# A change to a kernel

A Trainium2 kernel in raw Bass. Each change is traced through the code before it is run; then its result is given, and at the end why.

## The inputs

From the reference program:

~~~python
kernel_name = 'mk_adaln_d2_jaxref_r8_52d71f'
~~~

The reference program's inputs, by name, type and shape:

~~~text
L0_attn_x: float32 [4, 512, 256]
L0_attn_wq: float32 [256, 256]
L0_attn_bq: float32 [256]
L0_attn_wk: float32 [256, 64]
L0_attn_bk: float32 [64]
L0_attn_wv: float32 [256, 64]
L0_attn_bv: float32 [64]
L0_attn_wo: float32 [256, 256]
L0_attn_bo: float32 [256]
L0_attn_q_norm_scale: float32 [16]
L0_attn_k_norm_scale: float32 [16]
L0_ffn_weight: float32 [256, 256]
L0_ffn_scale_weight: float32 [256]
L0_ffn_bias: float32 [256]
L0_c: float32 [4, 256]
L0_wmod: float32 [256, 1536]
L1_attn_slope_rate: float32 [16, 1, 1]
L1_attn_w_qkv: float32 [6144, 256]
L1_attn_w_gate: float32 [2048, 256]
L1_attn_w_out: float32 [256, 2048]
L1_attn_norm_w: float32 [2048]
L1_ffn_gate_w: float32 [8, 256]
L1_ffn_w1: float32 [8, 256, 352]
L1_ffn_w2: float32 [8, 176, 256]
L1_ffn_sw1: float32 [176, 256]
L1_ffn_sw2: float32 [176, 256]
L1_ffn_sw3: float32 [256, 176]
L1_c: float32 [4, 256]
L1_wmod: float32 [256, 1536]
~~~

## The kernel

This version passes the check below. Parts that the changes do not touch are left out, as marked.

~~~python
from contextlib import ExitStack
import numpy as np
import concourse.bass as bass
from concourse import mybir
F32 = mybir.dt.float32
F32R = mybir.dt.float32r
F16 = mybir.dt.float16
BF16 = mybir.dt.bfloat16
U32 = mybir.dt.uint32
I32 = mybir.dt.int32
ALU = mybir.AluOpType
ACT = mybir.ActivationFunctionType
AX = mybir.AxisListType
P = 128
# ... lines 15 to 28 left out
PAIRS = H1 // 2
UNITS = 2 * B
E, I = 8, 176
FE = E * I
FA = FE + I
FT = -(-FA // P)
TE = FE // P
WF = 2 * KT * P + D
IH = I // 2
WX = KT * 2 * I + 2 * D
# ... lines 39 to 43 left out
class Names:
    def __init__(self, nc, ctx, stage):
        self.nc, self.ctx, self.stage = nc, ctx, stage
    def sb(self, name, shape, dt):
        return self.ctx.enter_context(self.nc.sbuf_tensor(f"{self.stage}_{name}", shape, dt))
    def psum(self):
        return self.ctx.enter_context(self.nc.psum_tensor(f"{self.stage}_psum", [P, 8, 512], F32))
    def sem(self, name):
        return self.nc.alloc_semaphore(f"{self.stage}_{name}")
    def sems(self, name, n):
        return [self.sem(f"{name}{k}") for k in range(n)]
def at(i, size=1):
    return slice(i, i + size) if isinstance(i, int) else bass.ds(i, size)
# ... lines 57 to 69 left out
def front_order():
# ... lines 71 to 89 left out
    order = ([("L stats", 0), ("L rstd", 0)] + decays(0, 5) + [("mod", 0), ("mod copy", 0), ("L norm", 0), ("cast",),
             ("xt", 0)] + decays(5, 7) + [("pj", 0, 0)] + decays(7, 8) + [("pj", 0, 1), ("mod", 1), ("sq", 0), ("std", 0),
             ("rms", 0), ("krot", 0), ("kt", 0), ("rp", 0), ("qt", 0, 0), ("mod", 2), ("mod copy", 1), ("va", 0),
             ("rp", 1), ("mod copy", 2)] + scores(0)[:2] + [("rp", 2)] + scores(0)[2:] + [("mod", 3)] + decays(8, 10)
             + [("mod copy", 3)])
# ... lines 95 to 101 left out
        for which in INTERLEAVE:
# ... lines 103 to 166 left out
class Carried:
    def __init__(self, t):
        half = t["yacc"][:, 0:2, :].rearrange("p t n -> p (t n)").bitcast(F16)
        self.wo = half[:, 0:KT * D].rearrange("p (k n) -> p k n", k=KT)
        self.bias, self.ones_row = half[:, KT * D:KT * D + D], half[:, KT * D + D:KT * D + D + P]
# ... lines 172 to 175 left out
class LastPost:
# ... lines 177 to 202 left out
    def scalar_aot(self, nc, act):
        act.wait_ge(self.ao_turned, 1)
        nc.scalar.copy(self.left.aot, self.ps[:, self.bank, :].bitcast(F16)[:, 0:KT * S].rearrange("p (k n) -> p k n", k=KT)
# ... lines 206 to 276 left out
    def scalar_ht(self, nc, act, i):
# ... lines 278 to 289 left out
        nc.scalar.copy(self.t["h_parts"][:, 0, :, b * S:], self.ht[:, :, :]).then_inc(self.high_done, 1)
    def lower(self, eng, engine, i):
        hp, cols = self.t["h_parts"], slice((B - 1) * S, B * S)
        eng.wait_ge(self.high_done, i + 1)
        engine.tensor_tensor(hp[:, 1, :, cols], self.ht[:, :, :], hp[:, 0, :, cols].bitcast(F32), ALU.subtract
# ... lines 295 to 304 left out
def front_stage(nc, t, d):
# ... lines 306 to 318 left out
    with ExitStack() as ctx:
# ... lines 320 to 360 left out
        wraw = t["wraw"][:, :].rearrange("p (k n) -> p k n", k=KT)
# ... lines 362 to 377 left out
        decays = ([t["wraw"][:, i * S:(i + 1) * S] for i in range(4)]
                  + [t["yacc"][:, TB + 2 * i:TB + 2 * i + 2, :].rearrange("p t n -> p (t n)") for i in range(6)])
        slot_full = n.sems("slot_full", SLOTS)
        cond_loaded, slope_loaded, x_loaded = n.sem("cond_loaded"), n.sem("slope_loaded"), n.sems("x_loaded", B)
        wmod_loaded, wqkv_loaded, wo_loaded = n.sems("wmod_loaded", 4), n.sem("wqkv_loaded"), n.sem("wo_loaded")
        bias_loaded, tables_loaded, ffn_loaded = n.sem("bias_loaded"), n.sem("tables_loaded"), n.sem("ffn_loaded")
        next_loaded, kt_loaded, stored = n.sem("next_loaded"), n.sems("kt_loaded", G0), n.sem("stored")
# ... lines 385 to 395 left out
        w_scaled, w_high, w_ready = n.sem("w_scaled"), n.sem("w_high"), n.sem("w_ready")
# ... lines 397 to 417 left out
        def filled(eng, ev):
            m = place[ev]
            eng.wait_ge(slot_full[m % SLOTS], m // SLOTS + 1)
        def emptied(eng, ev):
            eng.wait_ge(freed[ev[0]], number[ev])
        MODS = ((0, (0, 1)), (0, (2, 3, 4, 5)), (1, (0, 1, 2)), (1, (3, 4, 5)))
# ... lines 424 to 428 left out
        with nc.Block() as block:
            @block.sync
            def _(sp):
# ... lines 432 to 469 left out
                sp.dma_start(t["wraw"][:, :].rearrange("p (k n) -> p k n", k=KT), d["w1p"][0]).then_inc(next_loaded, 16)
# ... lines 471 to 474 left out
            def _(pe):
                for ev in order:
# ... lines 477 to 482 left out
                    if kind == "mod":
                        l, parts = MODS[ev[1]]
# ... lines 485 to 489 left out
                        for i, c in enumerate(parts):
# ... lines 491 to 496 left out
                    elif kind == "gb":
                        pe.wait_ge(ones_ready, 1)
                        pe.wait_ge(diag_ready, ev[1] + 1)
                        for half in range(2):
                            for part in range(2):
                                last = nc.tensor.matmul(out[:, half, :], ones[:, :], diag[:, part, half, :],
# ... lines 503 to 614 left out
            def _(act):
# ... lines 616 to 619 left out
                for ev in order:
# ... lines 621 to 627 left out
                    elif kind == "cast":
                        act.wait_ge(wqkv_loaded, 16)
                        nc.scalar.copy(wqkv[:, :, :], wqkv32).then_inc(wqkv_cast, 1)
                        act.wait_ge(bias_loaded, 16)
                        act.wait_ge(bias_zeroed, 1)
                        nc.scalar.copy(bias[0:1, :], bias32).then_inc(bias_cast, 1)
                    elif kind == "gb":
# ... lines 635 to 639 left out
                        nc.scalar.copy(t["gate"][:, ev[1]].rearrange("p (c b) n -> p c (b n)", c=2), banks(ev)
                                       ).then_inc(gates_copied, 1)
                        if ev[1] == 0:
                            act.wait_ge(ones_set, 1)
                            act.wait_ge(wo_loaded, 16)
                            nc.scalar.copy(wo[:, :, :], wo32).then_inc(wo_cast, 1)
                    elif kind == "w0":
                        act.wait_ge(next_loaded, 16)
                        nc.scalar.copy(w0[:, 0], wraw[:, :, 0:2 * P]).then_inc(w0_high, 1)
                    elif kind == "w ffn":
                        act.wait_ge(w_scaled, 1)
                        nc.scalar.copy(wp[:, 0], wffn).then_inc(w_high, 1)
                    elif kind == "diag" and ev[1] == 0:
                        act.wait_ge(ones_set, 1)
                        nc.scalar.copy(ones[:, :], ones32[:, :]).then_inc(ones_ready, 1)
# ... lines 655 to 668 left out
                    elif kind == "pj":
# ... lines 670 to 676 left out
                        nc.scalar.copy(qkv[:, 2 * i:2 * i + 2, :], banks(ev)[:, :, 0:QKV0]).then_inc(qkv_done, 1)
# ... lines 678 to 686 left out
                    elif kind == "kt":
# ... lines 688 to 692 left out
                        nc.scalar.copy(kall[:, b % 2, :], banks16(ev)[:, 0:S]).then_inc(kt_done, 1)
                    elif kind == "qt":
                        filled(act, ev)
                        nc.scalar.copy(qt[:, ev[2], :], banks16(ev)[:, 0:S]).then_inc(qt_done, 1)
                    elif kind == "q2":
                        filled(act, ev)
                        nc.scalar.copy(qt2[:, ev[1] % G0, :], banks16(ev)[:, 0:S]).then_inc(qt2_done, 1)
# ... lines 700 to 706 left out
                    elif kind == "at":
# ... lines 708 to 711 left out
                        nc.scalar.copy(aot[:, :, :], banks16(ev)[:, 0:KT * S].rearrange("p (k n) -> p k n", k=KT)
                                       ).then_inc(aot_done, 1)
                    elif kind == "ta":
# ... lines 715 to 721 left out
                        nc.scalar.copy(hp[:, 0, :, b * S:(b + 1) * S], ht[:, :, :]).then_inc(a_high, 1)
                    elif kind == "tb":
# ... lines 724 to 730 left out
                        nc.scalar.copy(hp[:, 0, :, b * S:(b + 1) * S], ht[:, :, :]).then_inc(b_high, 1)
            @block.vector
            def _(dve):
# ... lines 734 to 762 left out
                def columns(l):
# ... lines 764 to 776 left out
                    nc.vector.tensor_tensor(gpart[:, 1, 2 * l:2 * l + 2], gb, gpart[:, 0, 2 * l:2 * l + 2].bitcast(F32),
                                            ALU.subtract).then_inc(gate_parts, 1)
                for ev in order:
                    kind = ev[0]
                    if kind == "mod copy":
                        l, parts = MODS[ev[1]]
                        ev = ("mod", ev[1])
                        filled(dve, ev)
                        nc.vector.tensor_copy(t["mod"][:, l, parts[0]:parts[-1] + 1].rearrange("p c k b -> p (c k b)"),
                                              banks(ev)[:, 0, 0:len(parts) * KT * B]).then_inc(mod_copied, 1)
                        dve.wait_ge(mod_copied, ev[1] + 1)
                        for c in parts:
# ... lines 789 to 793 left out
                    elif kind == "w0":
                        dve.wait_ge(w0_high, 1)
                        nc.vector.tensor_tensor(w0[:, 1], wraw[:, :, 0:2 * P], w0[:, 0].bitcast(F32), ALU.subtract
                                                ).then_inc(w0_ready, 1)
                    elif kind == "w ffn":
# ... lines 799 to 801 left out
                        dve.wait_ge(w_high, 1)
                        nc.vector.tensor_tensor(wp[:, 1], wffn, wp[:, 0].bitcast(F32), ALU.subtract).then_inc(w_ready, 1)
# ... lines 804 to 843 left out
                    elif ev == ("krot", 0):
# ... lines 845 to 853 left out
                        nc.vector.tensor_tensor(own[:, :, :, 0:hd], rc_[:, :, H0:NH, 0:hd], rs_[:, :, H0:NH, hd:D0],
                                                ALU.subtract).then_inc(k_roped, 1)
                        nc.vector.tensor_tensor(own[:, :, :, hd:D0], rc_[:, :, H0:NH, hd:D0], rs_[:, :, H0:NH, 0:hd],
                                                ALU.add).then_inc(k_roped, 1)
                    elif kind == "rp":
# ... lines 859 to 869 left out
                        nc.vector.tensor_tensor(q[:, :, :, 0:hd], rc_[:, :, heads, 0:hd], rs_[:, :, heads, hd:D0], ALU.subtract)
# ... lines 871 to 880 left out
                    elif kind == "rope":
# ... lines 882 to 887 left out
                        nc.vector.tensor_tensor(q[:, :, :, 0:hd], rc_[:, :, 0:H0, 0:hd], rs_[:, :, 0:H0, hd:D0], ALU.subtract)
# ... lines 889 to 933 left out
                    elif kind in ("A low", "B low"):
# ... lines 935 to 938 left out
                        nc.vector.tensor_tensor(hp[:, 1, :, cols], ht[:, :, :], hp[:, 0, :, cols].bitcast(F32),
                                                ALU.subtract).then_inc(low, 1)
            @block.gpsimd
            def _(pool):
# ... lines 943 to 974 left out
                for ev in order:
# ... lines 976 to 1021 left out
                    elif kind == "krot" and ev[1]:
# ... lines 1023 to 1032 left out
                        nc.gpsimd.tensor_tensor(own[:, :, :, 0:hd], rc_[:, :, H0:NH, 0:hd], rs_[:, :, H0:NH, hd:D0],
                                                ALU.subtract).then_inc(k_roped, 1)
# ... lines 1035 to 1068 left out
def expert_raw(t):
    return t["wraw"][:, 0:2 * WF].rearrange("p (i n) -> p i n", i=2)
class LateNorm:
# ... lines 1072 to 1127 left out
    def vector_norm(self, nc, dve, n, b):
        dve.wait_ge(self.rstd_done, n + 1)
        for tt in range(TB):
            last = nc.vector.tensor_scalar(self.t["yacc"][:, b * TB + tt, :], self.t["x"][:, b * TB + tt, :],
                                           self.mv[:, tt, 0:1], self.rstd[:, tt:tt + 1], ALU.subtract, ALU.mult)
# ... lines 1133 to 1145 left out
    def scalar_high(self, nc, act, n, b):
        act.wait_ge(self.ht_done, n * KT + KT)
        nc.scalar.copy(self.t["h_parts"][:, 0, :, b * S:(b + 1) * S], self.ht[:, :, :]).then_inc(self.high_done, 1)
    def vector_low(self, nc, dve, n, b):
# ... lines 1150 to 1152 left out
        nc.vector.tensor_tensor(hp[:, 1, :, cols], self.ht[:, :, :], hp[:, 0, :, cols].bitcast(F32),
                                ALU.subtract).then_inc(self.low_done, 1)
# ... lines 1155 to 1162 left out
def attention1_stage(nc, t, d):
# ... lines 1164 to 1175 left out
    with ExitStack() as ctx:
        n = Names(nc, ctx, "attn1")
        wraw = t["wraw"][:, :].rearrange("p (k n) -> p k n", k=KT)
# ... lines 1179 to 1204 left out
        ring_full = n.sems("ring_full", RING)
        w_loaded, wo_loaded, mask_loaded = n.sem("w_loaded"), n.sem("wo_loaded"), n.sems("mask_loaded", 2)
        w_hi, w_ready = n.sems("w_hi", 3), n.sems("w_ready", 3)
        norm_loaded, norm_halved = n.sem("norm_loaded"), n.sem("norm_halved")
        wo_scaled, wo_hi, wo_ready = n.sem("wo_scaled"), n.sem("wo_hi"), n.sem("wo_ready")
        q_silu, q_hi, q_ready = n.sem("q_silu"), n.sem("q_hi"), n.sem("q_ready")
        k_silu, k_hi, k_ready = n.sem("k_silu"), n.sem("k_hi"), n.sem("k_ready")
        v_silu, v_hi, v_ready = n.sem("v_silu"), n.sem("v_hi"), n.sem("v_ready")
        gate_done = n.sem("gate_done")
        p_masked, p_hi, p_ready = n.sem("p_masked"), n.sem("p_hi"), n.sem("p_ready")
        o_full, gated, y_hi, y_ready = n.sem("o_full"), n.sem("gated"), n.sem("y_hi"), n.sem("y_ready")
        squared, summed = n.sem("squared"), n.sem("summed")
# ... lines 1217 to 1222 stand in the diff
            m = place[task]
            if task in first_tasks:
                return
            i = ring_tasks.index(task) - RING
            missing = 1 if isinstance(it, int) and it == PAIRS - 1 and i >= 0 and ring_tasks[i] in unmade else 0
            made_before = 1 if m % RING < AHEAD else 0
            eng.wait_ge(ring_full[m % RING], it * turns + (m // RING + 1 - missing - made_before))
        def emptied(eng, task, it):
            kind, u = task[0], task[1]
            if kind == "s":
                eng.wait_ge(p_masked, it * (UNITS * NB) + (u * NB + task[2] + 1))
            elif kind == "v":
                eng.wait_ge(v_silu, it * (2 * B) + (u + task[2] + 1))
            elif kind == "g":
                eng.wait_ge(gate_done, it * UNITS + (u + 1))
            else:
                eng.wait_ge({"q": q_silu, "k": k_silu}[kind], it * UNITS + (u + 2))
# ... lines 1240 to 1245 stand in the diff
            body(0, True, False)
            with eng.Fori(1, PAIRS - 1) as it:
                body(it, False, False)
            body(PAIRS - 1, False, True)
        with nc.Block() as block:
            @block.sync
            def _(sp):
                sp.dma_start(normw[:, :], d["norm_w"]).then_inc(norm_loaded, 16)
                for h in range(2):
                    sp.dma_start(mask[:, h, :], t["decay_dram"][h]).then_inc(mask_loaded[h], 16)
                sp.dma_start(woraw[:, :, :], d["wout"][0]).then_inc(wo_loaded, 16)
                sp.wait_ge(empty_set, 4)
                zeros = empty[:, :].unsqueeze(1).to_broadcast([P, B * TB, ROW - 1])
                ends = no_token[:, :].rearrange("p (e i) -> p e i", e=E)
                region = t["rows_dram"].rearrange("(e i p) n -> e p i n", e=E, p=P)
                sp.dma_start(region[E - 1, :, :, 0:ROW - 1], zeros).then_inc(emptied_rows, 16)
# ... lines 1262 to 1271 stand in the diff
                    sp.dma_start(woraw[:, :, :], d["wout"][bass.ds(it + 1, 1)].rearrange("a p k n -> (a p) k n")
                                 ).then_inc(wo_loaded, 16)
                    for h in range(2):
                        sp.wait_ge(p_masked, it * (UNITS * NB) + (UNITS - 1 + h) * NB)
                        sp.dma_start(mask[:, h, :], t["decay_dram"][bass.ds(it * 2 + (2 + h), 1)].rearrange(
# ... lines 1277 to 1282 stand in the diff
                sp.wait_ge(emptied_rows, 2 * 16 * E)
            @block.tensor
            def _(pe):
                def project(task, it):
                    kind, u = task[0], task[1]
                    unit = u + 1 if kind in "qk" else u
                    pair, unit = it + unit // UNITS, unit % UNITS
# ... lines 1290 to 1315 left out
                def output(task):
                    i = task[2]
                    for half in range(2):
                        tt = 2 * i + half
                        for m, (h, (a, c)) in enumerate([(h, tc) for h in range(2) for tc in TERMS]):
                            last = nc.tensor.matmul(ps[:, Y_BANK + i, half * D:(half + 1) * D],
# ... lines 1322 to 1409 left out
                for j in range(NB):
                    values(j, UNITS - 1, PAIRS - 1)
                pe.wait_ge(y_added, PAIRS * 2 * B - 2)
                for h in range(2):
                    pe.wait_ge(y_ready, PAIRS * UNITS - 1 + h)
                    for i in range(2):
                        for half in range(2):
                            tt = 2 * i + half
                            for m, (a, c) in enumerate(TERMS):
                                last = nc.tensor.matmul(ps[:, Y_BANK + i, half * D:(half + 1) * D],
                                                        yp[:, a, h, tt * P:(tt + 1) * P], wop[:, c, h, :],
                                                        start=(h == 0 and half == 0 and m == 0),
                                                        stop=(h == 1 and half == 1 and m == 2))
                        if h == 1:
                            last.then_inc(y_full, 1)
                pe.wait_ge(summed, PAIRS * UNITS)
# ... lines 1426 to 1435 left out
            def _(act):
                def split_weights(part, it):
                    if not isinstance(it, int) or it:
                        act.wait_ge(w_loaded, it * 16)
                    nc.scalar.copy(wp[:, 0, :, PART[part]], wraw[:, :, PART[part]]).then_inc(w_hi[part], 1)
                def silu_split(task, which, unit, it):
# ... lines 1442 to 1448 left out
                    nc.scalar.copy(qkp[:, (unit + 1) % 2, 0, which, :], qk[:, which, :]).then_inc(hi_sem, 1)
# ... lines 1450 to 1454 left out
                def values_of(i, u, it):
# ... lines 1456 to 1463 left out
                    nc.scalar.copy(vp[:, b % 2, 0, 2 * i:2 * i + 2, :], v[:, 2 * i:2 * i + 2, :]).then_inc(v_hi, 1)
                def scores_hi(u, j, it):
# ... lines 1466 to 1469 left out
                    nc.scalar.copy(pp[:, u % 2, 0, cols], p[:, cols]).then_inc(p_hi, 1)
                def finish_unit(u, it):
                    h = u % 2
                    act.wait_ge(gated, it * UNITS + (u + 1))
                    if h == 0 and late(it, u, 2):
                        act.wait_ge(y_full, it * (2 * B) + u)
                    nc.scalar.copy(yp[:, 0, h, :], y[:, h, :]).then_inc(y_hi, 1)
# ... lines 1477 to 1482 stand in the diff
                silu_split(("q", -1), 0, -1, 0)
                split_weights(0, 0)
                split_weights(2, 0)
                def body(it, first, last_pair):
                    for u in range(UNITS):
                        more = not (last_pair and u == UNITS - 1)
                        scores_hi(u, 0, it)
# ... lines 1490 to 1509 left out
                        if last_pair and u == TURN_AT + 1:
                            late_norm.scalar_high(nc, act, 0, 0)
                        if first and u == 3:
                            post.scalar_norm(nc, act, 1)
                        if u % 2 == 0:
                            values_of(0, u, it)
                        scores_hi(u, 3, it)
# ... lines 1517 to 1522 stand in the diff
                            if first:
                                act.wait_ge(post.ff_made, 1)
                            else:
                                act.wait_ge(y_full, it * (2 * B))
                            act.wait_ge(wo_scaled, it * 2 + 2)
                            nc.scalar.copy(wop[:, 0], woraw[:, :, :]).then_inc(wo_hi, 1)
                        if last_pair and u == NORM_AT:
# ... lines 1530 to 1534 left out
                act.wait_ge(raw_loaded, 48)
                nc.scalar.copy(t["rwp"][:, 0], t["rw"][:, :, :]).then_inc(rw_high, 1)
                for u in (UNITS - 2, UNITS - 1):
                    finish_unit(u, PAIRS - 1)
                act.wait_ge(routed, 1)
            @block.vector
            def _(dve):
                def low(out, whole, high, ready):
                    nc.vector.tensor_tensor(out, whole, high.bitcast(F32), ALU.subtract).then_inc(ready, 1)
# ... lines 1544 to 1574 left out
                def weights_low(part, it):
                    dve.wait_ge(w_hi[part], it + 1)
                    low(wp[:, 1, :, PART[part]], wraw[:, :, PART[part]], wp[:, 0, :, PART[part]], w_ready[part])
# ... lines 1578 to 1652 left out
                y_low(UNITS - 2, PAIRS - 1)
                for i in range(2):
                    add_output(UNITS - 1, i, PAIRS - 1)
                gate_unit(UNITS - 1, PAIRS - 1)
                y_low(UNITS - 1, PAIRS - 1)
# ... lines 1658 to 1661 left out
                for i in range(2):
                    add_output(UNITS + 1, i, PAIRS - 1)
                late_norm.vector_norm(nc, dve, 1, 1)
            @block.gpsimd
            def _(pool):
# ... lines 1667 to 1672 left out
                def weights_low(part, it):
                    pool.wait_ge(w_hi[part], it + 1)
                    nc.gpsimd.tensor_tensor(wp[:, 1, :, PART[part]], wraw[:, :, PART[part]],
                                            wp[:, 0, :, PART[part]].bitcast(F32), ALU.subtract).then_inc(w_ready[part], 1)
                def sum_unit(u, it):
                    b, h = (u % UNITS) // 2, u % 2
                    pool.wait_ge(squared, it * UNITS + (u + 1))
                    if h == 1:
# ... lines 1681 to 1686 stand in the diff
                for part in (1, 0, 2):
                    weights_low(part, 0)
                post.pool_rstd(nc, pool, 0)
                def body(it, first, last_pair):
                    for u in range(UNITS):
                        if first and u == 1:
                            nc.gpsimd.memset(yacc[:, NT - TB:NT, :], 0.0).then_inc(zeroed, 1)
                            nc.gpsimd.memset(ssq[:, S:2 * S], 0.0).then_inc(sums_zeroed, 1)
                            post.pool_biased(nc, pool)
                        if first and u == 3:
                            post.pool_rstd(nc, pool, 1)
                            nc.gpsimd.memset(ssq[:, 3 * S:4 * S], 0.0).then_inc(sums_zeroed, 1)
                            pool.wait_ge(sums_zeroed, 4)
                        if late(it, u, 2):
                            if first and u == 2:
                                pool.wait_ge(sums_zeroed, 3)
# ... lines 1703 to 1708 stand in the diff
                                                    ALU.subtract).then_inc(wo_ready, 1)
                        if last_pair and u == NORM_AT:
                            late_norm.pool_rms(nc, pool, 0, 0)
                            late_norm.pool_update(nc, pool, 0, 0)
                        if last_pair and u == TURN_AT - 1:
                            late_norm.pool_rstd(nc, pool, 0)
                        if last_pair and u == NEXT_AT:
# ... lines 1716 to 1719 left out
                for u in (UNITS - 2, UNITS - 1):
                    sum_unit(u, PAIRS - 1)
                late_norm.pool_rstd(nc, pool, 1)
class Router:
# ... lines 1724 to 1746 left out
        self.weight, self.to = n.sb("weight", [P, RING1], F32), n.sb("to", [P, RING1], I32)
# ... lines 1748 to 1780 left out
    def scalar_logits(self, nc, act, b, bank, logits_t):
        if b:
            act.wait_ge(self.logits_t_made, b)
        nc.scalar.copy(logits_t, bank[0:E, :]).then_inc(self.logits_t_done, 1)
# ... lines 1785 to 1793 left out
    def vector_choose(self, nc, dve, b, bank):
# ... lines 1795 to 1804 left out
        nc.vector.tensor_tensor(self.lead[:, :], self.best[:, :, 0], self.best[:, :, 1], ALU.subtract).then_inc(self.lead_done, 1)
# ... lines 1806 to 1893 left out
class JointNorm:
# ... lines 1895 to 1972 left out
    def scalar_high(self, nc, act, b):
        act.wait_ge(self.ht_done, b * KT)
        nc.scalar.copy(self.t["h_parts"][:, 0, :, b * S:(b + 1) * S], self.ht[:, :, :]).then_inc(self.high_done, 1)
    def vector_low(self, nc, dve, b):
# ... lines 1977 to 1979 left out
        nc.vector.tensor_tensor(hp[:, 1, :, cols], self.ht[:, :, :], hp[:, 0, :, cols].bitcast(F32),
                                ALU.subtract).then_inc(self.low_done, 1)
def experts_stage(nc, t, d):
    x, hh = t["x"], t["h_parts"]
    raw = t["wraw"]
    FS = FT - TE
    G_BANK, U_BANK, T_BANK, Y_BANK, R_BANK, ROUTE_BANK = 0, 1, 2, 4, 6, 7
    with ExitStack() as ctx:
        n = Names(nc, ctx, "experts")
# ... lines 1989 to 1995 stand in the diff
        rows_out = n.sb("rows_out", [P, 2, TB, ROW], F32)
        hidp = n.sb("hidp", [P, 2, 2, S], F32R)
        logits_t = raw[0:E, FS * WF:FS * WF + S]
        ps = t["psum"]
        norm = JointNorm(n, t, ps)
        route = Router(n, raw[:, WX:WX + SLOTS1 * E], raw[:, FS * WF:])
        spare = t["gate"][:, 0:2].rearrange("p l b n -> p (l b n)")
        hid = spare[:, 0:2 * S].rearrange("p (r n) -> p r n", r=2)
        upd = spare[:, 2 * S:4 * S].rearrange("p (t n) -> p t n", t=TB)
        sg = t["yacc"][:, 0:TB, :].rearrange("p t n -> p (t n)").rearrange("p (r n) -> p r n", r=2)
        rowt = t["yacc"][:, TB:, :].rearrange("p t n -> p (t n)")[:, 0:RING1 * ROW].rearrange("p (r n) -> p r n", r=RING1)
        result = raw[:, 0:RING1 * D].rearrange("p (r n) -> p r n", r=RING1)
        results = wx[:, :, :, :].rearrange("p a e n -> p (a e n)")[:, 0:2 * NT * D].bitcast(F32).rearrange(
# ... lines 2009 to 2019 stand in the diff
        upd_done, x_added = n.sem("upd_done"), n.sem("x_added")
        rows_made, rows_read, scattered = n.sem("rows_made"), n.sem("rows_read"), n.sems("scattered", 2)
        row_full, y_sent = n.sems("row_full", RING1), n.sems("y_sent", RING1)
        turned, t_high, t_low, h_made, t_silu, t_hid = (
            n.sem(s) for s in ("turned", "t_high", "t_low", "h_made", "t_silu", "t_hid"))
        hid_turned, ht_high, ht_low, y_made, y_scaled = (
            n.sem(s) for s in ("hid_turned", "ht_high", "ht_low", "y_made", "y_scaled"))
        results_in, pair_made = n.sems("results_in", len(PARTS)), n.sem("pair_made")
        y_sum, y_gated, x_final, stored = n.sem("y_sum"), n.sem("y_gated"), n.sem("x_final"), n.sem("stored")
        def bank(i):
# ... lines 2030 to 2037 stand in the diff
            return hh[0:IH, part, :, S + j % 2 * P:S + (j % 2 + 1) * P]
        def rows(b):
            return slice(b * TB, (b + 1) * TB)
        def free_rows(eng, b):
            if b >= 2:
                eng.wait_ge(scattered[b % 2], b // 2 * 2 * TB * 16)
        with nc.Block() as block:
# ... lines 2045 to 2055 stand in the diff
                    sp.wait_ge(scattered[c], B * TB * 16)
                for j in range(TILES):
                    r = j % RING1
                    if j >= RING1:
                        sp.wait_ge(turned, j - RING1 + 1)
                        sp.wait_ge(route.addressed, j - RING1 + 1)
                    at_block = sp.value_load(route.block_i[0:1, j:j + 1], min_val=0, max_val=E * B * TB - 1)
                    sp.dma_start(rowt[:, r, :], rows_dram[bass.ds(at_block, 1)].rearrange("a p n -> (a p) n")
# ... lines 2064 to 2076 left out
            def _(pe):
# ... lines 2078 to 2093 left out
                def gates(c):
                    b, f = c // FS, c % FS
                    if b == 0:
                        pe.wait_ge(s_low, f + 1)
# ... lines 2098 to 2104 left out
                def ups(c):
# ... lines 2106 to 2109 left out
                    hidden(1, U_BANK, c % FS, c // FS, u_made)
                def down(c):
                    b, f = c // FS, c % FS
# ... lines 2113 to 2115 left out
                    for tt in range(TB):
                        for m, (a, w) in enumerate(TERMS):
                            last = nc.tensor.matmul(ps[:, Y_BANK + tt // 2, tt % 2 * D:(tt % 2 + 1) * D],
                                                    hidp[:, c % 2, a, tt * P:(tt + 1) * P], wsh(w, f)[:, 2 * KT * P:WF],
                                                    start=(f == 0 and m == 0 and tt % 2 == 0),
                                                    stop=(f == FS - 1 and m == 2 and tt % 2 == 1 and b < B - 1))
                    last.then_inc(down_done, 1)
                def token_rows(b, half):
                    if b == 0 and half == 0:
                        pe.wait_ge(ident_ready, 1)
                    else:
                        pe.wait_ge(rows_read, 2 * b + half)
                    if b:
                        pe.wait_ge(norm.low_done, b)
                    for i in range(2):
                        tt = b * TB + half * 2 + i
# ... lines 2132 to 2167 left out
                token_rows(3, 1)
                rank(3)
                gates(4)
                route.tensor_count(nc, pe, bank(ROUTE_BANK))
                ups(4)
                down(2)
                gates(5)
                down(3)
# ... lines 2176 to 2183 stand in the diff
                    pe.wait_ge(row_full[j % RING1], (j // RING1 + 1) * 16)
                    if j >= 2:
                        pe.wait_ge(t_low, j - 1)
                    for k in range(KT):
                        last = nc.tensor.transpose(ps[:, j % 2, k * P:(k + 1) * P], rowt[:, j % RING1, k * P:(k + 1) * P],
                                                   t["ident"][:, :])
                    last.then_inc(turned, 1)
                def expert_of(j):
# ... lines 2192 to 2194 left out
                def hidden_of(j, e):
# ... lines 2196 to 2198 left out
                    for m, (k, (a, c)) in enumerate([(k, tc) for k in range(KT) for tc in TERMS]):
                        last = nc.tensor.matmul(ps[:, 2 + j % 2, 0:2 * I], turned_rows(j, a)[:, k, :],
                                                wx[:, c, bass.ds(e, 1), k * 2 * I:(k + 1) * 2 * I].rearrange("p e n -> p (e n)"),
# ... lines 2202 to 2211 left out
                def down_of(j, e):
# ... lines 2213 to 2215 left out
                    for m, (i, (a, c)) in enumerate([(i, tc) for i in range(2) for tc in TERMS]):
                        col = KT * 2 * I + i * D
                        last = nc.tensor.matmul(ps[:, 6 + j % 2, 0:D], turned_hidden(j, a)[:, i, :],
                                                wx[0:IH, c, bass.ds(e, 1), col:col + D].rearrange("p e n -> p (e n)"),
# ... lines 2220 to 2243 left out
                for half in range(2):
                    for c in range(2):
                        tt = (B - 1) * TB + 2 * half
                        last = nc.tensor.matmul(bank(Y_BANK + half), t["ident"][:, :],
                                                results[:, c, tt:tt + 2, :].rearrange("p t n -> p (t n)"),
                                                start=False, stop=(c == 1))
                    last.then_inc(pair_made, 1)
            @block.scalar
# ... lines 2252 to 2260 stand in the diff
                    act.wait_ge(g_made, c + 1)
                    if c >= 2:
                        act.wait_ge(hid_done, c - 1)
                    nc.scalar.activation(sg[:, c % 2, :], bank(G_BANK), ACT.Silu).then_inc(silu_done, 1)
                def high(c):
                    act.wait_ge(hid_done, c + 1)
                    if c >= 2:
                        act.wait_ge(down_done, c - 1)
                    nc.scalar.copy(hidp[:, c % 2, 0, :], hid[:, c % 2, :]).then_inc(hid_high, 1)
                def take_rows(b, half):
                    act.wait_ge(rows_made, 2 * b + half + 1)
                    free_rows(act, b)
                    nc.scalar.copy(rows_out[:, b % 2, 2 * half:2 * half + 2, 0:D],
# ... lines 2274 to 2280 left out
                def norm_high(b):
                    norm.scalar_high(nc, act, b)
                nc.scalar.copy(identr[:, :], t["ident"][:, :]).then_inc(ident_ready, 1)
                shared_high(0)
                copy_logits(0)
                shared_high(1)
                norm_ht(1)
# ... lines 2288 to 2294 stand in the diff
                take_rows(1, 0)
                take_rows(1, 1)
                high(0)
# ... lines 2298 to 2304 stand in the diff
                norm_rows(3)
                silu(2)
                copy_logits(2)
# ... lines 2308 to 2331 stand in the diff
                    if j < TILES:
                        act.wait_ge(turned, j + 1)
                        if j == 0:
                            act.wait_ge(down_done, LATE)
                        if j >= 2:
                            act.wait_ge(h_made, j - 1)
                        nc.scalar.copy(turned_rows(j, 0), bank(j % 2)[:, 0:D].rearrange("p (k n) -> p k n", k=KT)
# ... lines 2339 to 2348 left out
                    if 0 <= j < TILES:
# ... lines 2350 to 2352 left out
                        nc.scalar.copy(turned_hidden(j, 0), ps[0:IH, 4 + j % 2, 0:2 * P].rearrange("p (k n) -> p k n", k=2)
                                       ).then_inc(ht_high, 1)
                    j = s - 3
                    if j >= 0:
                        r = j % RING1
                        act.wait_ge(y_made, j + 1)
                        act.wait_ge(route.addressed, j + 1)
# ... lines 2360 to 2366 stand in the diff
                                             scale=route.weight[:, r:r + 1]).then_inc(y_scaled, 1)
                act.wait_ge(t_hid, TILES)
                silu(LATE)
                silu(LATE + 1)
                high(LATE)
                high(LATE + 1)
            @block.vector
            def _(dve):
                def shared_low(f):
# ... lines 2376 to 2385 stand in the diff
                    if c >= 2:
                        dve.wait_ge(hid_low, c - 1)
                    nc.vector.tensor_tensor(hid[:, c % 2, :], bank(U_BANK), sg[:, c % 2, :], ALU.mult).then_inc(hid_done, 1)
                def lower(c):
                    dve.wait_ge(hid_high, c + 1)
                    nc.vector.tensor_tensor(hidp[:, c % 2, 1, :], hid[:, c % 2, :], hidp[:, c % 2, 0, :].bitcast(F32),
                                            ALU.subtract).then_inc(hid_low, 1)
                def output(b):
                    dve.wait_ge(down_done, (b + 1) * FS)
# ... lines 2395 to 2438 left out
                norm_shift(2)
                choose(1)
                stats(3)
                meta(1)
                slots(1)
                hide(1)
                lower(0)
# ... lines 2446 to 2477 stand in the diff
                    if j < TILES:
                        dve.wait_ge(t_high, j + 1)
                        nc.vector.tensor_tensor(turned_rows(j, 1), bank(j % 2)[:, 0:D].rearrange("p (k n) -> p k n", k=KT),
                                                turned_rows(j, 0).bitcast(F32), ALU.subtract).then_inc(t_low, 1)
                    j = s - 1
                    if 0 <= j < TILES:
                        dve.wait_ge(t_silu, j + 1)
# ... lines 2485 to 2494 left out
                    if 0 <= j < TILES:
                        dve.wait_ge(ht_high, j + 1)
                        nc.vector.tensor_tensor(turned_hidden(j, 1), ps[0:IH, 4 + j % 2, 0:2 * P].rearrange(
                            "p (k n) -> p k n", k=2), turned_hidden(j, 0).bitcast(F32), ALU.subtract).then_inc(ht_low, 1)
# ... lines 2499 to 2513 left out
                for half in range(2):
                    part = slice((B - 1) * TB + 2 * half, (B - 1) * TB + 2 * half + 2)
                    dve.wait_ge(pair_made, half + 1)
                    nc.vector.tensor_tensor(upd[:, 2 * half:2 * half + 2, :],
                                            ps[:, Y_BANK + half, :].rearrange("p (t n) -> p t n", t=2),
                                            t["gate"][:, 3, B - 1:B, :].to_broadcast([P, 2, D]), ALU.mult).then_inc(y_gated, 1)
                    dve.wait_ge(y_gated, 5 + half)
                    nc.vector.tensor_tensor(x[:, part, :], x[:, part, :], upd[:, 2 * half:2 * half + 2, :], ALU.add
                                            ).then_inc(x_final, 1)
            @block.gpsimd
            def _(pool):
                def scatter(b, half):
                    pool.wait_ge(route.slot_done, b + 1)
                    pool.wait_ge(route.meta_set, b + 1)
                    pool.wait_ge(rows_read, 2 * b + half + 1)
                    for tt in (2 * half, 2 * half + 1):
                        for c in range(2):
                            nc.gpsimd.indirect_dma_start(
                                t["rows_dram"], bass.IndirectOffsetOnAxis(ap=route.slot[:, b, c, tt:tt + 1], axis=0),
# ... lines 2533 to 2546 left out
                for j in range(TILES):
                    r = j % RING1
                    pool.wait_ge(y_scaled, j + 1)
                    nc.gpsimd.indirect_dma_start(
                        t["y_dram"], bass.IndirectOffsetOnAxis(ap=route.to[:, r:r + 1], axis=0),
                        result[:, r, :], None).then_inc(y_sent[r], 16)
ALL_STAGES = [front_stage, attention1_stage, experts_stage]
def build(nc, ins, out):
    d = dram_views(ins)
    with ExitStack() as ctx:
        n = Names(nc, ctx, "all")
        t = {
# ... lines 2559 to 2567 left out
            "yacc": n.sb("yacc", [P, NT, D], F32),
            "rms": n.sb("rms", [P, NT], F32),
            "ones1": n.sb("ones1", [P, 1], F32),
            "wraw": n.sb("wraw", [P, KT * 8 * P], F32),
            "rw": n.sb("rw", [P, KT, E], F32),
            "wop": n.sb("wop", [P, 2, KT, D], F32R),
            "psum": n.psum(),
            "rwp": n.sb("rwp", [P, 2, KT, E], F32R),
# ... lines 2576 to 2581 stand in the diff
            before = nc.snapshot_sems()
            stage(nc, t, d)
            if stage is not ALL_STAGES[-1]:
                nc.clear_and_free_semaphores(nc.allocated_since(before))
                nc.all_engine_barrier()
def dram_views(ins):
    return {
        "x": ins["x"],
# ... lines 2590 to 2606 left out
        "wx": ins["wx"],
    }
def laid_out(i):
# ... lines 2610 to 2634 left out
    for p in range(PAIRS):
# ... lines 2636 to 2639 left out
    r["wout"] = np.ascontiguousarray(a["L1_attn_w_out"].T.reshape(PAIRS, 2, P, D).transpose(0, 2, 1, 3))
# ... lines 2641 to 2654 left out
    r["wx"] = np.ascontiguousarray(np.concatenate([w1, w2.reshape(E, P, 2 * D)], 2))
    return r
def kernel(**inputs):
# ... lines 2658 to 2661 left out
    ins = {k: nc.dram_tensor(f"in_{k}", v.shape, mybir.dt.from_np(v.dtype), kind="ExternalInput").ap()
           for k, v in arrays.items()}
    out = nc.dram_tensor("out", (P, NT, D), F32, kind="ExternalOutput").ap()
# ... lines 2665 to 2667 left out
~~~

## The check

Each version is built for the chip and then run in the instruction-level simulator with its race detector on. The run must end, and the outputs must be finite and agree with the reference within bounds. A version can fail by a data race, a semaphore race, a deadlock, NaN or inf, wrong values, a read of memory that it has not written, or a refusal by the build. The simulator fills memory that was never written with NaN and refuses most reads of bytes that still belong to an earlier tile.

## Change 1, to the kernel above

~~~diff
--- before.py
+++ after.py
@@ -1217,6 +1217,7 @@
         y_full, y_added = n.sem("y_full"), n.sem("y_added")
         zeroed, raw_loaded, ones_set = n.sem("zeroed"), n.sem("raw_loaded"), n.sem("ones_set")
         empty_set, emptied_rows = n.sem("empty_set"), n.sem("emptied_rows")
+        wx_loaded, wx_high, wx_split, wx_stored = n.sems("wx_loaded", 2), n.sem("wx_high"), n.sem("wx_split"), n.sem("wx_stored")
         def bank(task):
             return ps[:, place[task] % RING, :]
         def filled(eng, task, it):
@@ -1240,6 +1241,10 @@
         PART = (slice(0, 2 * P), slice(2 * P, 7 * P), slice(7 * P, 8 * P))
         COLUMN = {("q", 0): 0, ("k", 0): P, ("q", 1): 2 * P, ("k", 1): 3 * P, ("g", 0): 4 * P, ("v", 0): 5 * P,
                   ("g", 1): 7 * P}
+        WH = WX // 2
+        staged = t["wraw"][:, 0:3 * WH]
+        wx_low = (staged[:, 0:WH], staged[:, 2 * WH:3 * WH])
+        wx_hi = staged[:, WH:2 * WH].bitcast(F32R)
         def late(it, u, units):
             return not isinstance(it, int) or it * UNITS + u >= units
         def over_pairs(eng, body):
@@ -1262,10 +1267,21 @@
                 with nc.allow_non_contiguous_dma(reason="one number per row"):
                     for e in range(E):
                         sp.dma_start(region[e, :, :, ROW - 1:ROW], ends[:, e, :].unsqueeze(2)).then_inc(emptied_rows, 16)
+                def split_expert(it):
+                    for half in range(2):
+                        sp.dma_start(wx_low[half], d["wx"][bass.ds(it, 1), :, half * WH:(half + 1) * WH].rearrange(
+                            "a p n -> (a p) n")).then_inc(wx_loaded[half], 16)
+                    for half in range(2):
+                        parts = t["wx_dram"][bass.ds(it, 1), :, :, half * WH:(half + 1) * WH].rearrange("e p a n -> (e p) a n")
+                        sp.wait_ge(wx_split, it * 2 + (half + 1))
+                        sp.dma_start(parts[:, 0, :], wx_hi.bitcast(F32)).then_inc(wx_stored, 16)
+                        sp.dma_start(parts[:, 1, :], wx_low[half]).then_inc(wx_stored, 16)
                 with sp.Fori(0, PAIRS - 1) as it:
                     sp.dma_start(region[bass.ds(it, 1), :, :, 0:ROW - 1].rearrange("a p i n -> (a p) i n"), zeros
                                  ).then_inc(emptied_rows, 16)
                     sp.wait_ge(w_ready[2], it + 1)
+                    split_expert(it)
+                    sp.wait_ge(wx_stored, it * 64 + 64)
                     sp.dma_start(wraw[:, :, :], d["w1p"][bass.ds(it + 1, 1)].rearrange("a p k n -> (a p) k n")
                                  ).then_inc(w_loaded, 16)
                     sp.wait_ge(wo_ready, it + 1)
@@ -1277,6 +1293,8 @@
                             "a p n -> (a p) n")).then_inc(mask_loaded[h], 16)
                 sp.dma_start(t["rw"][:, :, :], d["router"]).then_inc(raw_loaded, 16)
                 sp.wait_ge(w_ready[2], PAIRS)
+                split_expert(PAIRS - 1)
+                sp.wait_ge(wx_stored, PAIRS * 64)
                 for i in range(2):
                     sp.dma_start(expert_raw(t)[:, i, :], d["wf"][:, i, :]).then_inc(raw_loaded, 16)
                 sp.wait_ge(raw_loaded, 48)
@@ -1477,6 +1495,11 @@
                     if late(it, u, 2):
                         act.wait_ge(summed, it * UNITS + (u - 1))
                     nc.scalar.activation(sq[:, h, :], ps[:, O_BANK + h, :], ACT.Square).then_inc(squared, 1)
+                def high_half(half, it):
+                    act.wait_ge(wx_loaded[half], it * 16 + 16)
+                    if half:
+                        act.wait_ge(wx_stored, it * 64 + 32)
+                    nc.scalar.copy(wx_hi, wx_low[half]).then_inc(wx_high, 1)
                 split_weights(1, 0)
                 post.scalar_aot(nc, act)
                 silu_split(("k", -1), 1, -1, 0)
@@ -1517,6 +1540,8 @@
                         if u % 2 == 0:
                             values_of(1, u, it)
                         gate_of(u, it)
+                        if u in (1, 3):
+                            high_half(u // 2, it)
                         if first and u == 0:
                             post.scalar_norm(nc, act, 0)
                         if u == 2:
@@ -1681,6 +1706,10 @@
                         pool.wait_ge(summed, it * UNITS + u)
                     cols = ssq[:, b * S:(b + 1) * S]
                     nc.gpsimd.tensor_tensor(cols, cols, sq[:, h, :], ALU.add).then_inc(summed, 1)
+                def low_half(half, it):
+                    pool.wait_ge(wx_high, it * 2 + (half + 1))
+                    nc.gpsimd.tensor_tensor(wx_low[half].bitcast(F32R), wx_low[half], wx_hi.bitcast(F32), ALU.subtract
+                                            ).then_inc(wx_split, 1)
                 sums_zeroed = n.sem("sums_zeroed")
                 for b in (0, 2):
                     nc.gpsimd.memset(ssq[:, b * S:(b + 1) * S], 0.0).then_inc(sums_zeroed, 1)
@@ -1703,6 +1732,8 @@
                             sum_unit(u - 2, it)
                         if first and u == 2:
                             post.pool_fed(nc, pool)
+                        if u in (1, 3):
+                            low_half(u // 2, it)
                         if u == 2:
                             pool.wait_ge(wo_hi, it + 1)
                             nc.gpsimd.tensor_tensor(wop[:, 1], woraw[:, :, :], wop[:, 0].bitcast(F32),
@@ -1989,7 +2020,6 @@
         w_first, w_second = n.sb("w_first", [P, 2, WF], F32R), n.sb("w_second", [P, WF], F32R)
         w_third = t["wop"][:, :, :, :].rearrange("p a k n -> p (a k n)")[:, 0:WF]
         wx = n.sb("wx", [P, 2, E, WX], F32R)
-        xraw = n.sb("xraw", [P, WX], F32)
         spare_r = t["wop"][:, :, :, :].rearrange("p a k n -> p (a k n)")
         identr = spare_r[:, WF:WF + P]
         rwp = t["rwp"]
@@ -2009,11 +2039,10 @@
             "p (c t n) -> p c t n", c=2, n=D)
         PARTS = [slice(0, 2), slice(2, TB)] + [slice(b * TB, (b + 1) * TB) for b in range(1, B)]
         LATE = FS * (B - 1)
-        xraws = (xraw[:, :], raw[:, 0:WX])
         rows_dram = t["rows_dram"].rearrange("(b p) n -> b p n", p=P)
         ident_ready = n.sem("ident_ready")
         s_high, s_low = n.sem("s_high"), n.sem("s_low")
-        raw_loaded, w_high, w_vector = n.sems("raw_loaded", 2), n.sem("w_high"), n.sem("w_vector")
+        wx_loaded = n.sem("wx_loaded")
         g_made, u_made = n.sem("g_made"), n.sem("u_made")
         silu_done, hid_done, hid_high, hid_low, down_done = (
             n.sem(s) for s in ("silu_done", "hid_done", "hid_high", "hid_low", "down_done"))
@@ -2030,8 +2059,6 @@
             return ps[:, i, :]
         def wsh(a, f):
             return w_first[:, a, :] if f == 0 else (w_second, w_third)[a][:, :]
-        def wait_lows(eng, e):
-            eng.wait_ge(w_vector, e + 1)
         def turned_rows(j, part):
             return hh[:, part, :, j % 2 * P:(j % 2 + 1) * P]
         def turned_hidden(j, part):
@@ -2045,11 +2072,7 @@
             @block.sync
             def _(sp):
                 for e in range(E):
-                    if e == 1:
-                        sp.wait_ge(s_low, FS)
-                    if e >= 2:
-                        wait_lows(sp, e - 2)
-                    sp.dma_start(xraws[e % 2], d["wx"][e]).then_inc(raw_loaded[e % 2], 16)
+                    sp.dma_start(wx[:, :, e, :].bitcast(F32), t["wx_dram"][e]).then_inc(wx_loaded, 16)
                 sp.wait_ge(route.map_done, 2)
                 sp.wait_ge(norm.turned, (B - 1) * KT)
                 for c in range(2):
@@ -2176,8 +2199,7 @@
                 ups(5)
                 down(4)
                 down(5)
-                for e in range(E):
-                    wait_lows(pe, e)
+                pe.wait_ge(wx_loaded, 16 * E)
                 pe.wait_ge(route.map_done, 2)
                 experts = []
                 def turn(j):
@@ -2252,9 +2274,6 @@
             def _(act):
                 def shared_high(f):
                     nc.scalar.copy(wsh(0, f), expert_raw(t)[:, f, :]).then_inc(s_high, 1)
-                def w_higher(e):
-                    act.wait_ge(raw_loaded[e % 2], (e // 2 + 1) * 16)
-                    nc.scalar.copy(wx[:, 0, e, :], xraws[e % 2]).then_inc(w_high, 1)
                 def copy_logits(b):
                     route.scalar_logits(nc, act, b, bank(ROUTE_BANK if b else LOGITS_BANK), logits_t)
                 def silu(c):
@@ -2288,7 +2307,6 @@
                 norm_high(1)
                 take_rows(0, 0)
                 weigh(0)
-                w_higher(0)
                 silu(0)
                 take_rows(0, 1)
                 copy_logits(1)
@@ -2298,7 +2316,6 @@
                 norm_rows(2)
                 silu(1)
                 weigh(1)
-                w_higher(1)
                 norm_ht(2)
                 norm_high(2)
                 high(1)
@@ -2308,24 +2325,18 @@
                 norm_ht(3)
                 take_rows(2, 0)
                 norm_high(3)
-                w_higher(2)
                 weigh(2)
                 take_rows(2, 1)
                 high(2)
-                w_higher(3)
                 copy_logits(3)
                 take_rows(3, 0)
                 silu(3)
-                w_higher(4)
-                w_higher(5)
                 weigh(3)
                 take_rows(3, 1)
                 high(3)
                 silu(4)
                 high(4)
-                w_higher(6)
                 silu(5)
-                w_higher(7)
                 high(5)
                 for s in range(TILES + 3):
                     j = s
@@ -2360,7 +2371,7 @@
                         if j >= RING1:
                             act.wait_ge(y_sent[r], j // RING1 * 16)
                         elif j == 0:
-                            act.wait_ge(w_vector, E)
+                            act.wait_ge(s_low, FS)
                             act.wait_ge(route.logits_made, B)
                             act.wait_ge(route.map_done, 2)
                         nc.scalar.activation(result[:, r, :], ps[:, 6 + j % 2, 0:D], ACT.Identity,
@@ -2376,10 +2387,6 @@
                     dve.wait_ge(s_high, f + 1)
                     nc.vector.tensor_tensor(wsh(1, f), expert_raw(t)[:, f, :], wsh(0, f).bitcast(F32), ALU.subtract
                                             ).then_inc(s_low, 1)
-                def w_lower(e):
-                    dve.wait_ge(w_high, e + 1)
-                    nc.vector.tensor_tensor(wx[:, 1, e, :], xraws[e % 2], wx[:, 0, e, :].bitcast(F32), ALU.subtract
-                                            ).then_inc(w_vector, 1)
                 def hide(c):
                     dve.wait_ge(u_made, c + 1)
                     dve.wait_ge(silu_done, c + 1)
@@ -2446,32 +2453,24 @@
                 norm_shift(3)
                 norm_low(2)
                 lower(1)
-                w_lower(0)
                 hide(2)
-                w_lower(1)
                 choose(2)
                 norm_low(3)
                 meta(2)
                 slots(2)
                 lower(2)
-                w_lower(2)
-                w_lower(3)
                 output(0)
                 choose(3)
                 hide(3)
                 meta(3)
                 slots(3)
                 lower(3)
-                w_lower(4)
-                w_lower(5)
                 hide(4)
                 route.vector_map(nc, dve, bank(ROUTE_BANK))
                 output(1)
                 hide(5)
                 lower(4)
                 lower(5)
-                w_lower(6)
-                w_lower(7)
                 output(2)
                 for s in range(TILES + 2):
                     j = s
@@ -2576,6 +2575,7 @@
             "out": out,
             "rows_dram": nc.dram_tensor("expert_rows", (E * B * S, ROW), F32, kind="Internal").ap(),
             "y_dram": nc.dram_tensor("expert_results", ((2 + E) * B * S, D), F32, kind="Internal").ap(),
+            "wx_dram": nc.dram_tensor("expert_weight_parts", (E, P, 2, WX), F32, kind="Internal").ap(),
             "decay_dram": nc.dram_tensor("decay_masks", [H1, P, S], F32, kind="Internal").ap(),
         }
         for stage in ALL_STAGES:
~~~

### Trace

1. The diff, in order.
 - Attention names: five semaphores, `wx_loaded[2]`, `wx_high`, `wx_split`, `wx_stored`.
 - `staged` views three blocks of `t["wraw"]`: low 0, high, low 1.
 - SP: `split_expert(it)` loads expert `it` and stores its parts to `wx_dram`, in the loop and once for `PAIRS - 1`.
 - ACT: `high_half` at u = 1, 3. Pool: `low_half` at u = 1, 3.
 - Experts: `xraw`, `xraws`, `w_higher`, `w_lower`, `wait_lows` go; SP loads `wx` from `wx_dram`; PE waits `wx_loaded` 16·E; ACT's j = 0 wait becomes `s_low, FS`.
 - Build: DRAM tensor `wx_dram` (E, P, 2, WX).

2. Sizes. A bank holds 512 fp32, and `half * D:(half + 1) * D` fills it, so D = 256 and KT = 2. WX = 2·352 + 512 = 1216, WH = 608, and the staged blocks are 0:608, 608:1216 and 1216:1824. `wraw` has 2·8·128 = 2048 columns, so all fit. `emptied_rows` reaches E + 1 + (PAIRS − 1) DMAs and is awaited at 2·16·E, which gives PAIRS = 8 = E. Trips 0..6 plus the tail therefore write all eight experts.

3. Does staging overwrite pair weights still being split? SP runs `sp.wait_ge(w_ready[2], it + 1)` and then the load. The old code overwrote all of `wraw` with `w1p` behind that same wait. In the tail only 0:1536 was overwritten (WF = 768). The extra 1536:1824 is k = 1, n = 512..800, part 1, whose split instruction also reads k = 0 in the old range; its order is the same. Whether an unprinted late-norm buffer lives above 1536 is in lines left out; no printed line puts one there.

4. Counts on trip 0. Loads bring `wx_loaded[0]` and `[1]` to 16. ACT u = 1 waits 16, writes `wx_hi`, and `wx_high` = 1. Pool waits 1, subtracts in place, and `wx_split` = 1. SP stores two DMAs, `wx_stored` = 32. ACT u = 3 waits 32 and reuses `wx_hi`; then `wx_high` = 2, `wx_split` = 2 and `wx_stored` = 64. Trip 3 starts at 192, with waits 224 and 256. The tail uses 480 and 512. Per half, `wx_loaded` goes 16 to 128.

5. Can 32 be reached by mixed DMAs, since a semaphore shared between transfers may fill early (the Trainium skill's DMA page)? Stores 3 and 4 wait `wx_split` 2, which needs ACT's second copy, which itself sits behind the 32. Only stores 1 and 2 can contribute, so 32 means both landed. The 64 is the full total. The next load of each half follows that 64 on SP.

6. Does the in-place subtract collide? ACT's read of `wx_low[half]` ends before `wx_high`, Pool waits it, and the store waits `wx_split`. ACT's overwrite of `wx_hi` follows the store, which follows Pool's read. Input and output patterns are identical and elementwise. Pool and ACT stay in SBUF, and both write F32R as the existing weight split does.

7. Is there a cycle? SP now delays `w1p` for it + 1 until ACT u = 3. A `split_weights(part, it + 1)` on ACT before that point would hang. Its calls in the body are left out. The printed reads limit them: `wp` has one copy per pair; part 0 serves q and k of head 0, last for unit 6; parts 1 and 2 serve units 6 and 7. Overwriting before u = 3 would spoil that pair. Pool's prologue makes parts 1, 0, 2 of pair 0, so on trip 0 `w_ready[2]` is met before u = 1; for later pairs that is likely too.

8. Neighbours on the queues. Pool u = 2 waits `wo_hi`, which ACT produces after its u = 1 copy. ACT u = 3 needs stores from SP, which at that point waits only on `wx_split`. First-pair `post.scalar_norm(…, 1)` and `post.pool_rstd(…, 1)` precede the u = 3 halves on both queues. SP's mask and `wout` loads for the next pair come later in the trip, and pair `it` has its own from the trip before. `raw_loaded` 48 is awaited by ACT after its body, past the last halves. No cycle shows.

9. `wx_dram` is fully written: both halves, both parts, 128 rows. SP waits `wx_stored` 512 in the stage, and a barrier follows. The new DMA into `wx[:, :, e, :].bitcast(F32)` is F32 to F32, so HWDGE meets no cast. PE's single wait at 128 is the complete sum of eight loads. `results` aliases `wx`, but holds result rows only after the experts run.

10. What went with `w_vector`? PE's old waits also put `turn` after `hide(5)`. `turn` writes banks 0 and 1, which are G_BANK and U_BANK. `down(5)` multiplies both parts of `hidp`, and the low part is written by `lower(5)`, behind `hide(5)` on VectorE, behind `silu_done`. The wait lines of `down` are left out, but that operand must be awaited by a passing kernel. Banks 2 and up come after `t_low`, issued after all the removed calls.

11. ACT's `result` is `raw[:, 0:RING1*D]`. Old readers included the `xraws[1]` splits, now gone; the remaining readers include `shared_high` and `shared_low` of `expert_raw`. `act.wait_ge(s_low, FS)` follows both, since each low waits `s_high`. SP's `rowt` loads lost `wait_lows(sp, 5)`, but still wait `map_done`, `norm.turned` and `scattered`.

12. Did `w_lower`'s wait on ACT hide an order, say `choose(2)` behind `weigh(1)`? `choose(1)` runs before the first `w_lower` and faces the same reuse after `weigh(0)`, so the order cannot have come from there. `hide` and `lower` carry their own `hid_low`, `hid_high` waits; `output(b)` waits `down_done`.

13. Could F32R matmul operands filled by DMA be objected to? Values were rounded when written as F32R, and the bytes are copied unchanged; the Trainium skill does not say that a build checks the producer.

14. Forecast: the riskiest new access is ACT's second write of `wx_hi` against the outgoing store, closed by `act.wait_ge(wx_stored, it * 64 + 32)`. Next is PE's `turn` without `w_vector`, closed through the low part that `down(5)` needs. The remaining doubt lies in left-out call positions; a pass is expected.

Verdict before the run: it passes the check (chance of passing: 80 in 100).

### Result

The version passed the check. It also gave the right result on a Trainium2 chip.

## Why change 1 passed

A near version failed with a semaphore race:

~~~text
SemaphoreRace: Activation (I-6724) waits for semaphore $184 attn1_wx_loaded >= 16, which can be met by SP (I-4349) (incremented it to 16) and also by SP (I-4354) (incremented it to 32): on hardware the wait may pass after either.
~~~

From that version to this one:

~~~diff
--- before.py
+++ after.py
@@ -1218,5 +1218,5 @@
         zeroed, raw_loaded, ones_set = n.sem("zeroed"), n.sem("raw_loaded"), n.sem("ones_set")
         empty_set, emptied_rows = n.sem("empty_set"), n.sem("emptied_rows")
-        wx_loaded, wx_high, wx_split, wx_stored = n.sem("wx_loaded"), n.sem("wx_high"), n.sem("wx_split"), n.sem("wx_stored")
+        wx_loaded, wx_high, wx_split, wx_stored = n.sems("wx_loaded", 2), n.sem("wx_high"), n.sem("wx_split"), n.sem("wx_stored")
         def bank(task):
             return ps[:, place[task] % RING, :]
@@ -1271,5 +1271,5 @@
                     for half in range(2):
                         sp.dma_start(wx_low[half], d["wx"][bass.ds(it, 1), :, half * WH:(half + 1) * WH].rearrange(
-                            "a p n -> (a p) n")).then_inc(wx_loaded, 16)
+                            "a p n -> (a p) n")).then_inc(wx_loaded[half], 16)
                     for half in range(2):
                         parts = t["wx_dram"][bass.ds(it, 1), :, :, half * WH:(half + 1) * WH].rearrange("e p a n -> (e p) a n")
@@ -1497,5 +1497,5 @@
                     nc.scalar.activation(sq[:, h, :], ps[:, O_BANK + h, :], ACT.Square).then_inc(squared, 1)
                 def high_half(half, it):
-                    act.wait_ge(wx_loaded, it * 32 + 16 * (half + 1))
+                    act.wait_ge(wx_loaded[half], it * 16 + 16)
                     if half:
                         act.wait_ge(wx_stored, it * 64 + 32)
~~~

The place that could most easily have broken is the pair of loads that SP issues back to back in `split_expert`, with no wait between them. In the near version both add 16 to one `wx_loaded`, and ACT waits `it * 32 + 16 * (half + 1)`. The message says the wait for `attn1_wx_loaded >= 16` can be met by SP (I-4349), which brings it to 16, and also by SP (I-4354), which brings it to 32. These are likely the two half loads of trip 0.

The Trainium skill's page on DMA gives the reason: a transfer's engines each post their own increment, so two DMAs in flight on one semaphore can fill a count before the first has fully landed. ACT could then copy a half that is still partly stale.

Here `.then_inc(wx_loaded[half], 16)` and `act.wait_ge(wx_loaded[half], it * 16 + 16)` give each half its own semaphore. The next increment of the same one is a trip later, behind `sp.wait_ge(wx_stored, it * 64 + 64)`, which needs both halves split and therefore needs ACT past both waits.

The stores may share `wx_stored`: the second pair is issued after `wx_split` reaches `it * 2 + 2`, which needs ACT past `it * 64 + 32`.

The trace in hindsight. The forecast was right. Step 4 counted the per-half values, 16 to 128, and step 5 applied the shared-semaphore rule, but to `wx_stored` only. The trace never said why `wx_loaded` needs two semaphores, the point on which the near version failed; step 14 named `wx_hi` as riskiest instead. Step 9 took 128 as the complete sum, rightly. Steps 3, 7, 10 and 12 rested on left-out lines: late-norm buffers, the calls of `split_weights`, the waits of `down`, and what `choose` and `weigh` wait for. The pass, in the simulator and on the chip, shows no failure from those doubts in these runs. Step 13's doubt about DMA-filled F32R operands is settled for the build.

To carry over. When a change issues several DMAs without a wait between them and a consumer waits for one, check that none of the others can add to that semaphore; a partial count on a shared semaphore does not identify which transfer landed.
